# A change to a kernel

A Trainium2 kernel in raw Bass. Each change is traced through the code before it is run; then its result is given, and at the end why.

## The inputs

From the reference program:

~~~python
kernel_name = 'mk_conv_attn_hybrid_d2_conv_nhwc768_r4_7e7bc7'
~~~

The reference program's inputs, by name, type and shape:

~~~text
x: float32 [8, 32, 32, 192]
L0_conv_qkv_w: float32 [192, 576]
L0_conv_qkv_b: float32 [576]
L0_conv_proj_w: float32 [192, 192]
L0_conv_proj_b: float32 [192]
L0_conv_rel_pos_h: float32 [63, 16]
L0_conv_rel_pos_w: float32 [63, 16]
L1_attn_Wq: float32 [192, 192]
L1_attn_bq: float32 [192]
L1_attn_Wk: float32 [192, 192]
L1_attn_bk: float32 [192]
L1_attn_Wv: float32 [192, 192]
L1_attn_bv: float32 [192]
L1_ffn_W1: float32 [16, 192, 192]
L1_ffn_b1: float32 [16, 192]
L1_ffn_W2: float32 [16, 192, 192]
L1_ffn_b2: float32 [16, 192]
L1_ffn_Wg: float32 [16, 192]
L1_ffn_bg: float32 [16]
~~~

## The kernel

This version passes the check below. Parts that the changes do not touch are left out, as marked.

~~~python
from contextlib import ExitStack
import concourse.bass as bass
import numpy as np
from concourse import mybir
F32 = mybir.dt.float32
F16 = mybir.dt.float16
I32 = mybir.dt.int32
ALU = mybir.AluOpType
ACT = mybir.ActivationFunctionType
AX = mybir.AxisListType
P = 128
B, HI, WI, C = 8, 32, 32, 192
# ... lines 13 to 25 left out
ROUNDS = T // PAIR
# ... lines 27 to 35 left out
def attention(nc, name, rel, scale, QK, RL, RLH, VN, OD, onehot_dram, head, early=None):
# ... lines 37 to 43 left out
    UNITS = GH * KT
# ... lines 45 to 49 left out
    with ExitStack() as ctx:
        def sb(n, shape, dt):
            return ctx.enter_context(nc.sbuf_tensor(f"{name}_{n}", shape, dt))
        def sem(n):
            return ctx.enter_context(nc.semaphore(f"{name}_{n}"))
        if rel:
            A = [[sb(f"qrows{i}_{c}", [KR, GH, L], F16) for c in range(NA)] for i in range(2)]
            K = [sb(f"krows{i}", [KR, GH, L], F16) for i in range(2)]
            AM = [head.AM, [sb(f"qmax1_{h}", [P, 2, L], F16) for h in range(2)]]
        else:
            A = [[sb(f"qrows{i}", [KR, GH, L], F16)] for i in range(2)]
            K = [sb(f"krows{i}", [KR, GH, L], F16) for i in range(2)]
            AM = [head.AM, [sb("qmax1", [P, 2, L], F16)] * 2]
        KM = [head.KM, sb("kmax1", [P, 2, L], F16)]
        V = [sb(f"v{i}", [P, KT, GH, VW], F32) for i in range(2)]
        PT = sb("probs", [P, 2, GH, 512], F32)
# ... lines 66 to 70 left out
        psS = ctx.enter_context(nc.psum_tensor(f"{name}_psS", [P, 4, 512], F32))
        psR = ctx.enter_context(nc.psum_tensor(f"{name}_psR", [P, 3, 512], F32))
        psO = ctx.enter_context(nc.psum_tensor(f"{name}_psO", [P, 512], F32))
# ... lines 74 to 94 left out
        NROW = NA
# ... lines 96 to 153 left out
        def _(pool):
# ... lines 155 to 168 left out
            def load_max_terms(s, buf, r, n):
                of = slice(64 * r + HD * n, 64 * r + HD * n + HD)
# ... lines 171 to 209 left out
            def step(s, u, last):
                for blk in range(BLK):
                    pool.wait_ge(pvdone, s * PVS + blk + 2)
                    nc.gpsimd.sem_inc(paced, 1)
                    if not last:
                        load_maxima(s + 2, u, blk)
                    load(s + 1, 1 - u, blk)
# ... lines 217 to 261 left out
            def step(i, u, jobs, base, first, last):
                s = 2 * i + u
                more = not (last and u == 1)
                if early is not None and u == 0 and not first:
                    early.tokens(sp, (i - 1) * early.per, ROUNDS * PAIR // P - (ITERS - 2) * early.per if last else early.per)
                for blk in range(BLK):
                    if rel and blk % KT < KT - 2:
                        rel_rows(s, u, blk + 2)
                    if early is not None and first and blk % 5 == 3:
                        sp.wait_ge(pvdone, s * PVS + blk + 2)
                        early.weights(sp, u, blk // 5)
                    if early is not None and last and u == 0 and blk == 6:
                        for qh in range(QH):
                            sp.wait_ge(stored[qh], 16 + 16 * 2 * NG)
                    if early is not None and last and u == 0 and blk in range(6, 12):
                        sp.wait_ge(pvdone, s * PVS + blk + 2)
                        early.attn(sp, OD, blk - 6)
                    if blk == 4 and not (first and u == 0):
                        store(s - 1, 1, base, back_number(jobs, u, -1, 1))
                    if blk == KT + 4:
                        store(s, 0, base, back_number(jobs, u, 0, 0))
                if more:
                    row_of_maxima(1 - u, base + rows_number(jobs, u) + 4)
                else:
                    store(s, 1, base, back_number(jobs, u, 0, 1))
# ... lines 287 to 296 left out
        def _(pe):
            def job(jn, j, base, slot, free, buf, halves, rows):
                pe.wait_ge(ring_free, base + free)
                if j[0] == "max":
# ... lines 301 to 303 left out
                    mm = nc.tensor.matmul(psR[:, slot, :], AM[b][half][at, p, P * qt:P * qt + P],
                                          KM[b][at, p, 512 * half:512 * half + 512], start=True, stop=True)
                elif j[0] == "rows":
                    pe.wait_ge(maxed, rows + 1)
                    mm = nc.tensor.transpose(psR[0:UNITS, slot, 0:P], MC[:, :], ident[:, :])
                else:
                    pe.wait_ge(otc, halves + QH * j[1] + j[2] + 2)
                    for qt in range(4):
                        mm = nc.tensor.transpose(psR[:, slot, P * qt:P * qt + P],
                                                 OT[:, j[2], P * qt:P * qt + P], ident[:, :])
                mm.then_inc(ring_full, 1)
            def scores_pair(buf, kt, qh, pair, n, pairs):
                pe.wait_ge(exped, pairs + n + 1)
                for j in range(2):
                    keys, queries = slice(P * kt, P * kt + P), slice(512 * qh, 512 * qh + 512)
                    h = 2 * pair + j
                    mm = nc.tensor.matmul(psS[:, (2 * n + j) % 4, :], K[buf][:, h, keys], A[buf][kt % NA][:, h, queries],
                                          start=True, stop=True)
                mm.then_inc(scores, 1)
            def pv(buf, blk, blks, halves):
# ... lines 324 to 327 left out
                for h in range(GH):
                    mm = nc.tensor.matmul(psO[VS * h:VS * h + VW, :], V[buf][:, kt, h, :], PT[:, blk % 2, h, :],
                                          start=(kt == 0), stop=(kt == KT - 1))
                mm.then_inc(pvdone, 1)
            def step(i, u, jobs, base, first, last, slot, free):
                s = 2 * i + u
                blks, halves = s * BLK, s * QH
                pe.wait_ge(mrow, s * (16 * NROW) + 16 * NROW)
                pe.wait_ge(loaded[u], i * (16 * NLOAD) + 16 * NLOAD)
                for blk in range(BLK):
                    kt, qh = blk % KT, blk // KT
                    if blk == MAXBLK and not last:
                        pe.wait_ge(loadedm[u], i * (16 * NLOADM) + 32 * NLOADM)
                    if rel and kt >= 2:
                        pe.wait_ge(relrow[blk % 2], s * (16 * NREL) + 16 * (3 * qh + kt // 2))
                    js = jobs[u][blk]
                    def some(part):
                        for jn, j in part:
                            job(jn, j, base, slot(jn), free(jn), u, halves, s + 1)
                    def last_pv():
                        if blk >= 1:
                            pv(u, blk - 1, blks, halves)
                        elif not (first and u == 0):
                            pv(1 - u, BLK - 1, blks - BLK, halves - QH)
                    scores_pair(u, kt, qh, 0, 2 * blk, 2 * blks)
                    scores_pair(u, kt, qh, 1, 2 * blk + 1, 2 * blks)
                    some(js[:2])
                    last_pv()
                    some(js[2:])
                if last and u == 1:
                    pv(u, BLK - 1, blks, halves)
                    for jn, j in jobs[u][BLK]:
                        job(jn, j, base, slot(jn), free(jn), u, halves, s + 1)
# ... lines 361 to 380 left out
        def _(act):
# ... lines 382 to 389 left out
            def step(i, u, first, last, before):
                s = 2 * i + u
                for n in range(2 * BLK):
                    blk, pair = n // 2, n % 2
                    act.wait_ge(scores, s * SCORES + n + 1)
                    act.wait_ge(pvdone, s * PVS + blk + 1)
                    b0 = 2 * n % 4
                    nc.scalar.activation(PT[:, blk % 2, 2 * pair:2 * pair + 2, :], psS[:, b0:b0 + 2, :], ACT.Exp,
                                         scale=scale).then_inc(exped, 1)
                    if n == 1 and not (first and u == 0):
                        copy_out(s - 1, 1, before(u - 1, 1))
                    if n == 2 * KT + 1:
                        copy_out(s, 0, before(u, 0))
                if last and u == 1:
                    copy_out(s, 1, before(u, 1))
# ... lines 405 to 428 left out
        def _(dve):
# ... lines 430 to 432 left out
            def job(jn, j, base, slot, buf, steps):
# ... lines 434 to 442 left out
                elif j[0] == "rows":
                    if steps is not None:
                        dve.wait_ge(mrow, steps * (16 * NROW) + 16 * NROW)
                    nc.vector.tensor_scalar(MT[:, :], psR[0:UNITS, slot, 0:P], -1.0 / MAXSCALE, None, ALU.mult)\
                        .then_inc(ring_free, 1)
                else:
# ... lines 449 to 451 left out
                    nc.vector.reciprocal(RC[:, :, :], o[:, :, HD:HD + 1]).then_inc(recips, 1)
                    dve.wait_ge(recips, half + 1)
                    dve.wait_ge(stored[qh], steps * 16 + (16 * j[1] + 16))
                    nc.vector.tensor_tensor(OS[:, qh, :, :], o[:, :, 0:HD], RC[:, :, :].to_broadcast([P, 4 * GH, HD]),
                                            ALU.mult).then_inc(ring_free, 1)
            for n, j in enumerate(FIRST):
                job(n, j, 0, first_slot(n), 0, None)
            def step(i, u, jobs, base, slot):
                for js in jobs[u]:
                    for jn, j in js:
                        job(jn, j, base, slot(jn), u, 2 * i + u)
# ... lines 463 to 469 left out
def attention_pairs(nc, name, scale, QK, VN, OD, onehot_dram, head, early):
    TERMS = ((0, 0), (0, 1), (1, 0))
    R = len(TERMS) * HD
    PAIRS = GH // 2
    BLK = QH * KT
    UNITS = GH * KT
# ... lines 476 to 484 left out
    with ExitStack() as ctx:
        def sb(n, shape, dt):
            return ctx.enter_context(nc.sbuf_tensor(f"{name}_{n}", shape, dt))
        def sem(n):
            return ctx.enter_context(nc.semaphore(f"{name}_{n}"))
        A = [head.A, sb("qrows1", [P, PAIRS, L], F16)]
        K = [head.K, sb("krows1", [P, PAIRS, L], F16)]
        V = [sb(f"v{i}", [P, KT, GH, VW], F32) for i in range(2)]
        PT = sb("probs", [P, 2, GH, 512], F32)
        MX = sb("halfmax", [P, UNITS, 2], F32)
        MC = sb("rowmax", [P, UNITS], F32)
# ... lines 496 to 500 left out
        psR = ctx.enter_context(nc.psum_tensor(f"{name}_psR", [P, RING, 1024], F32))
        psS = ctx.enter_context(nc.psum_tensor(f"{name}_psS", [P, BANKS, 512], F32))
        psO = ctx.enter_context(nc.psum_tensor(f"{name}_psO", [P, 512], F32))
# ... lines 504 to 520 left out
        NROW = 16 * GH
# ... lines 522 to 579 left out
            def step(s, u, first):
                for blk in range(BLK):
                    if blk == 0 and not first:
                        pool.wait_ge(scores, s * SCORES + 1)
                        nc.gpsimd.sem_inc(paced, 1)
                        head.load_step(pool, s + 1, A[1 - u], K[1 - u], loaded[1 - u])
                    if blk in (6, 8):
                        pool.wait_ge(pvdone, s * PVS + blk + 2)
                        nc.gpsimd.sem_inc(paced, 1)
                        load_values(s + 1, 1 - u, blk // 2 - 3)
# ... lines 590 to 596 left out
        def _(sp):
            def row_of_maxima(buf, qh, unit):
                sp.wait_ge(exped, unit + 1)
                for h in range(GH):
                    row, of = 64 * (h // 2) + R, slice(KT // QH * h, KT // QH * h + KT // QH)
                    sp.dma_start(A[buf][row:row + 1, h % 2, 512 * qh:512 * qh + 512].rearrange("o (t q) -> o t q", q=P),
                                 MT[of, qh, :]).then_inc(mrow, 16)
# ... lines 604 to 609 left out
            for i in range(2):
                for r in range(2):
                    row = 64 * r + R
                    sp.dma_start(K[i][row:row + 1, :, :], onehot_dram[REL:REL + 1, :].rearrange("k (o t) -> k o t", o=1)
                                 .to_broadcast([1, PAIRS, L])).then_inc(const_dma, 16)
            head.wait_projected(sp)
            row_of_maxima(0, 0, 0)
            def step(i, u, jobs, base, first, last):
                s = 2 * i + u
                more = not (last and u == 1)
                for blk in range(BLK):
                    if blk == TOKENS and u == 0 and not first:
                        sp.wait_ge(pvdone, s * PVS + blk + 2)
                        early.tokens(sp, (i - 1) * early.per, ROUNDS * PAIR // P - (ITERS - 2) * early.per if last else early.per)
                    if blk == NEXT + 1:
                        row_of_maxima(u, 1, s * SCORES + place(NEXT, GH) + 1)
                    if blk == AHEAD + 1 and more:
                        row_of_maxima(1 - u, 0, s * SCORES + place(AHEAD, GH) + 1)
                    if first and blk % 5 == 3:
                        sp.wait_ge(pvdone, s * PVS + blk + 2)
                        early.weights(sp, u, blk // 5)
                    if last and u == 0 and blk == 6:
                        for qh in range(QH):
                            sp.wait_ge(stored[qh], 16 + 16 * 2 * NG)
                    if last and u == 0 and blk in range(6, 12):
                        sp.wait_ge(pvdone, s * PVS + blk + 2)
                        early.attn(sp, OD, blk - 6)
                    if blk == 4 and not (first and u == 0):
                        store(s - 1, 1, base, number_of(jobs, u, ("back", -1, 1)))
                    if blk == KT + 4:
                        store(s, 0, base, number_of(jobs, u, ("back", 0, 0)))
                if not more:
                    store(s, 1, base, number_of(jobs, u, ("back", 0, 1)))
# ... lines 643 to 652 left out
        def _(pe):
            def job(n, j, base, slot, buf, halves):
                pe.wait_ge(ring_free, base + n + 1)
                if j[0] == "max":
                    qh, t, pair, kh, _ = max_of(j[1])
                    b, q = (buf + j[2]) % 2, 512 * qh + P * t
                    for r in range(2):
                        of = slice(64 * r, 64 * r + R)
                        mm = nc.tensor.matmul(psR[:, slot, 512 * r:512 * r + 512], A[b][of, pair, q:q + P],
                                              K[b][of, pair, 512 * kh:512 * kh + 512], start=True, stop=True)
                else:
                    pe.wait_ge(otc, halves + QH * j[1] + j[2] + 2)
                    for qt in range(4):
                        mm = nc.tensor.transpose(psR[:, slot, P * qt:P * qt + P],
                                                 OT[:, j[2], P * qt:P * qt + P], ident[:, :])
                mm.then_inc(ring_full, 1)
            def two_scores(s, buf, kt, qh, pair, m, first):
# ... lines 670 to 672 left out
                for r in range(2):
                    of = slice(64 * r, 64 * r + R + 1)
                    nc.tensor.matmul(psS[:, bank(m + r), :], K[buf][of, pair, keys], A[buf][of, pair, queries],
                                     start=True, stop=True).then_inc(scores, 1)
            def row(half, m, combined, free):
# ... lines 678 to 680 left out
                of = slice(UNITS // QH * half, UNITS // QH * half + UNITS // QH)
                nc.tensor.transpose(psS[0:UNITS // QH, bank(m), 0:P], MC[:, of], ident[:, :]).then_inc(scores, 1)
            def pv(s, buf, i, blk, part, end=False):
# ... lines 684 to 690 left out
                for h in range(GH):
                    mm = nc.tensor.matmul(psO[VS * h:VS * h + VW, cols], V[buf][:, kt, h, :],
                                          PT[:, blk % 2, 2 * (h % 2) + h // 2, cols],
                                          start=(kt == 0 and part == 0), stop=(kt == KT - 1 and part == 1))
                if part == 1:
                    mm.then_inc(pvdone, 1)
            def step(i, u, jobs, base, first, last, shift):
                s = 2 * i + u
                end, start = last and u == 1, first and u == 0
                pe.wait_ge(mrow, s * (QH * NROW) + NROW)
                for blk in range(BLK):
                    kt, qh = blk % KT, blk // KT
                    if blk == NEXT and not end:
                        pe.wait_ge(loaded[1 - u], i * NLOAD + (1 + u) * NLOAD)
                    if blk == KT:
                        pe.wait_ge(mrow, s * (QH * NROW) + QH * NROW)
                    def last_values(part):
                        if blk >= 1:
                            pv(s, u, i, blk - 1, part, end)
                        elif not start:
                            pv(s - 1, 1 - u, i + u - 1, BLK - 1, part)
                    for pair in range(PAIRS):
                        two_scores(s, u, kt, qh, pair, place(blk, 2 * pair, end), start)
                        for n, j in jobs[u][blk][:1] if pair == 0 else jobs[u][blk][1:]:
                            job(n, j, base, (n + shift) % RING, u, s * QH)
                        if pair == 0:
                            last_values(0)
                    if blk == NEXT:
                        m = place(blk, GH)
                        row(1, m, 2 * s + 2, s * SCORES + (m + 2 - BANKS))
                    if blk == AHEAD and not end:
                        m = place(blk, GH)
                        row(0, m, 2 * s + 3, s * SCORES + (m + 2 - BANKS))
                    last_values(1)
                if end:
                    pv(s, u, i, BLK - 1, 0, end)
                    pv(s, u, i, BLK - 1, 1, end)
                    for n, j in jobs[u][BLK]:
                        job(n, j, base, (n + shift) % RING, u, s * QH)
# ... lines 730 to 745 left out
        def _(act):
# ... lines 747 to 753 left out
            def row(half, s, m, done):
# ... lines 755 to 757 left out
                nc.scalar.activation(MT[:, half, :], psS[0:UNITS // QH, bank(m), 0:P], ACT.Copy, scale=-1.0 / MAXSCALE).then_inc(exped, 1)
            def step(i, u, first, last, before):
                s = 2 * i + u
                end = last and u == 1
                for blk in range(BLK):
                    for o in range(GH):
                        m = place(blk, o, end)
                        act.wait_ge(scores, s * SCORES + m + 2)
                        if o == 0:
                            act.wait_ge(pvdone, s * PVS + blk + 1)
                        nc.scalar.activation(PT[:, blk % 2, o, :], psS[:, bank(m), :], ACT.Exp, scale=scale)\
                            .then_inc(exped, 1)
                    if blk == NEXT:
                        row(1, s, place(blk, GH), s * (QH * NROW) + NROW)
                    if blk == AHEAD and not end:
                        row(0, s, place(blk, GH), s * (QH * NROW) + 2 * NROW)
                    if blk == 0 and not (first and u == 0):
                        copy_out(s - 1, 1, before(u - 1, 1))
                    if blk == KT:
                        copy_out(s, 0, before(u, 0))
                if end:
                    copy_out(s, 1, before(u, 1))
# ... lines 780 to 806 left out
        def _(dve):
# ... lines 808 to 810 left out
            def job(n, j, base, slot, s):
                dve.wait_ge(ring_full, base + n + 1)
                if j[0] == "max":
# ... lines 814 to 816 left out
                    if j[1] % HALF == HALF - 1:
                        dve.wait_ge(ring_free, base + n + RING + 1)
                        of = slice(UNITS // QH * qh, UNITS // QH * qh + UNITS // QH)
                        nc.vector.tensor_tensor(MC[:, of], MX[:, of, 0], MX[:, of, 1], ALU.max).then_inc(maxed, 1)
                else:
# ... lines 822 to 824 left out
                    nc.vector.reciprocal(RC[:, :, :], o[:, :, HD:HD + 1]).then_inc(recips, 1)
                    dve.wait_ge(recips, half + 1)
                    dve.wait_ge(stored[qh], s * 16 + (16 * j[1] + 16))
                    nc.vector.tensor_tensor(OS[:, qh, :, :], o[:, :, 0:HD], RC[:, :, :].to_broadcast([P, 4 * GH, HD]),
                                            ALU.mult).then_inc(ring_free, 1)
            for n in range(PROLOGUE):
                job(n, ("max", n, 0), 0, n % RING, None)
            def step(i, u, jobs, base, shift):
                for blk in jobs[u]:
                    for n, j in blk:
                        job(n, j, base, (n + shift) % RING, 2 * i + u)
# ... lines 836 to 842 left out
def project(nc, name, first, IN, W, CONST, QK, VN, head, RL=None, RLH=None, ON=None, X2=None):
    NT = PAIR // P
# ... lines 845 to 847 left out
    with ExitStack() as ctx:
        def sb(n, shape, dt=F32):
            return ctx.enter_context(nc.sbuf_tensor(f"{name}_{n}", shape, dt))
        def ps(n, shape):
            return ctx.enter_context(nc.psum_tensor(f"{name}_{n}", shape, F32))
        def sem(n):
            return ctx.enter_context(nc.semaphore(f"{name}_{n}"))
# ... lines 855 to 863 left out
        else:
            O = sb("attn", [P, NT, C])
            XM = sb("xm", [P, NT, C])
        WQK = sb("wqk", [CC, 2, 2 * C])
# ... lines 868 to 874 left out
        BQK = sb("bqk", [P, NCH])
        SC = sb("sc", [P, NCH])
# ... lines 877 to 879 left out
        PROJ = [psV[:, 0, :], psV[:, 1, :], psR[:, 0, :], psR[:, 1, :]]
# ... lines 881 to 919 left out
        else:
            OTs = sb("attnT", [CC, 2, 2, P])
            WP = sb("wproj", [CC, 2, C])
# ... lines 923 to 929 left out
            made = sem("made")
# ... lines 931 to 1035 left out
        def _(pool):
# ... lines 1037 to 1042 left out
            with pool.Fori(0, ROUNDS) as j:
# ... lines 1044 to 1050 left out
                else:
# ... lines 1052 to 1063 left out
                    nc.gpsimd.tensor_tensor(X[:, :, :], X[:, :, :], BP[:, :].rearrange("p (o c) -> p o c", o=1)
                                            .to_broadcast([P, NT, C]), ALU.add).then_inc(xb, 1)
# ... lines 1066 to 1075 left out
        def _(pe):
            pe.wait_ge(wload, NW)
            if not first:
                pe.wait_ge(made, 2)
# ... lines 1080 to 1082 left out
            def turn_attn(i, j):
# ... lines 1084 to 1088 left out
                for c in range(2):
                    mm = nc.tensor.transpose(psQ[0:CC, i % 2, P * c:P * c + P], O[:, i, CC * c:CC * c + CC], ident[:, :])
                mm.then_inc(otp, 1)
            def proj(i, j):
                pe.wait_ge(ots, j * NT + i + 3)
                pe.wait_ge(x2, j * NT + i + 1)
                for c in range(2):
                    mm = nc.tensor.matmul(PROJ[i % 4][:, 0:C], OTs[:, i % 2, c, :], WP[:, c, :], start=(c == 0), stop=(c == 1))
                mm.then_inc(pps, 1)
            def turn_x(i, j):
# ... lines 1099 to 1101 left out
                for c in range(2):
                    mm = nc.tensor.transpose(psR[0:CC, 2 + i % 2, P * c:P * c + P], XM[:, i, CC * c:CC * c + CC],
                                             ident[:, :])
                mm.then_inc(xtp, 1)
            def round_of(j, last):
# ... lines 1107 to 1118 left out
                for m in range(NCH):
                    for q in range(PAIR // 512):
# ... lines 1121 to 1123 left out
                        for c in range(2):
                            mm = nc.tensor.matmul(psQ[:, n % 2, :], WQK[:, c, P * m:P * m + P],
                                                  XN[:, c, 512 * q:512 * q + 512], start=(c == 0), stop=(c == 1))
                        mm.then_inc(qps, 1)
# ... lines 1128 to 1131 left out
                for t in range(NT):
# ... lines 1133 to 1136 left out
                    for c in range(2):
                        mm = nc.tensor.matmul(psV[:, t // 2 % 2, C * (t % 2):C * (t % 2) + C],
                                              XN[:, c, P * t:P * t + P], WV[:, c, :], start=(c == 0), stop=(c == 1))
                    if t % 2 == 1:
                        mm.then_inc(vps, 1)
                if ahead:
                    pe.wait_ge(dchain, (j + 1) * DC + DC)
                if first:
                    for n in range(0, NR, 2):
# ... lines 1146 to 1154 left out
                        for x in range(RX):
                            for i, (part, of) in enumerate(((0, 0), (0, 1), (1, 0))):
                                for side in range(2):
# ... lines 1158 to 1168 left out
                                    mm = nc.tensor.matmul(o[:, :, x, :], table.rearrange("p k h -> p (k h)"),
                                                          q[:, :, xx, :] if hw == 0 else q[:, :, :, xx],
                                                          start=(i == 0), stop=(i == 2))
                                    if x == RX - 1 and i == 2:
                                        mm.then_inc(rps, 1)
# ... lines 1174 to 1180 left out
        def _(act):
# ... lines 1182 to 1189 left out
            with act.Fori(0, ROUNDS) as j:
# ... lines 1191 to 1209 left out
                for m in range(NCH + 1):
                    for q in range(PAIR // 512 if m < NCH else 0):
                        act.wait_ge(qps, j * (4 * NCH) + (n + 1))
                        nc.scalar.activation(QF[:, m, 512 * q:512 * q + 512], psQ[:, n % 2, :], ACT.Identity,
                                             bias=BQK[:, m:m + 1], scale=1.0).then_inc(qf, 1)
# ... lines 1215 to 1217 left out
                    if m > 0:
                        act.wait_ge(qf, j * (4 * NCH) + (4 * m + 2))
                        nc.scalar.activation(HL[0][:, m - 1, :], QF[:, m - 1, :], ACT.Identity,
                                             scale=SC[:, m - 1:m]).then_inc(hi, 1)
# ... lines 1222 to 1230 left out
        def _(dve):
# ... lines 1232 to 1255 left out
            def group_moments(j):
# ... lines 1257 to 1259 left out
                link(j, 5, nc.vector.tensor_tensor(D2[:, :], D[:, :], D[:, :], ALU.mult))
                link(j, 6, nc.vector.tensor_tensor(D2[:, :], D2[:, :], MV[:, :, 1], ALU.add))
            def group_variance(j):
                dve.wait_ge(gps, j * 2 + 2)
                link(j, DC, nc.vector.tensor_scalar(VE[:, :], psR[0:CC, 1, 0:4], EPS, None, ALU.add))
            def group_norm(j):
                dve.wait_ge(rsq, j + 1)
                dve.wait_ge(vt, j * (NT // 2) + 2)
                for k in range(4):
                    c, b = k % 2, k // 2
                    nc.vector.tensor_scalar(XN[:, c, b * L:b * L + L], X[:, c, b * L:b * L + L], GM[:, k:k + 1],
                                            RS[:, k:k + 1], ALU.subtract, ALU.mult).then_inc(xnorm, 1)
            def residual_and_norm(j):
                dve.wait_ge(xb, j + 1)
                for q in range(NT // 4 + 1):
                    tiles = range(4 * q, 4 * q + 4)
                    at = j * (3 * NT // 4) + 3 * q
                    if q < NT // 4:
                        for t in tiles:
                            dve.wait_ge(pps, j * NT + (t + 1))
                            nc.vector.tensor_tensor(X[:, t, :], PROJ[t % 4][:, 0:C], X[:, t, :], ALU.add).then_inc(x2, 1)
# ... lines 1281 to 1290 left out
                        nc.vector.tensor_scalar(VE[:, 4 * q:4 * q + 4], MV[:, 4 * q:4 * q + 4, 1], EPS, None, ALU.add)\
                            .then_inc(st, 1)
                    if q > 0:
                        dve.wait_ge(rsq, j * (NT // 4) + q)
                        for t in range(4 * q - 4, 4 * q):
                            nc.vector.tensor_scalar(XM[:, t, :], X[:, t, :], MV[:, t, 0:1], RS[:, t:t + 1],
                                                    ALU.subtract, ALU.mult).then_inc(xm, 1)
            def low_half(j, m, tokens=slice(0, PAIR)):
                dve.wait_ge(hi, j * NCH + m + 1)
                dve.wait_ge(qkst, j * 192 + 16)
                half = nc.vector.scalar_tensor_tensor(HL[1][:, m, tokens], QF[:, m, tokens], SC[:, m:m + 1],
                                                      HL[0][:, m, tokens], ALU.mult, ALU.subtract)
# ... lines 1303 to 1306 left out
            def round_of(j, last):
# ... lines 1308 to 1316 left out
                for n in range(NT // 2):
# ... lines 1318 to 1323 left out
                    for t in range(2):
                        ins = nc.vector.tensor_tensor(
                            VT[:, b, :, kt + t, :, 0:HD],
                            psV[:, n % 2, C * t:C * t + C].rearrange("p (g h d) -> p g h d", g=NG, h=GH),
                            BV2[:, C * t:C * t + C].rearrange("p (g h d) -> p g h d", g=NG, h=GH), ALU.add)
# ... lines 1329 to 1358 left out
NTILE = T // P + E_N
CM = C + 2
EMPTY = 1 << 20
def route(nc, name, early, ON, WG, BG, X3, TR, IXA, ready):
    NT = PAIR // P
    EPS = 1e-5
    with ExitStack() as ctx:
        def sb(n, shape, dt=F32):
            return ctx.enter_context(nc.sbuf_tensor(f"{name}_{n}", shape, dt))
        def ps(n, shape):
            return ctx.enter_context(nc.psum_tensor(f"{name}_{n}", shape, F32))
        def sem(n):
            return ctx.enter_context(nc.semaphore(f"{name}_{n}"))
        XR = early.X
        Os = [early.O, sb("attn", [P, 2, NG, KT, GH * HD])]
        XT = sb("xT", [CC, 2, PAIR])
# ... lines 1375 to 1380 left out
        WS = sb("wgSums", [P, E_N])
        MS = sb("meanPart", [P, NT, E_N])
        LG = sb("logits", [P, NT, E_N])
        LM = sb("top", [P, NT, 1])
        EQ = sb("isTop", [P, NT, E_N])
        OH = sb("chosen", [P, ROUNDS, NT, E_N])
        PRE = [sb(f"chosenUpTo{i}", [P, NT, E_N]) for i in range(2)]
        RUN = sb("chosenBefore", [P, E_N])
        DESC = sb("descending", [P, NT, E_N])
        PW = sb("ranks", [P, NT, E_N])
        RK = sb("rank", [P, NT, 1])
# ... lines 1392 to 1408 stand in the diff
        NTe = sb("tilesOf", [E_N, 1])
        NTi = sb("tilesOfInt", [E_N, 1], I32)
        NTB = sb("tilesOfWide", [E_N, P])
        UPTO = sb("upto", [E_N, E_N])
        END = sb("tileEnds", [P, E_N])
        GE = sb("past", [P, E_N])
        JP = sb("tileNumber", [P, 1])
        TL = sb("tileList", [P, 1])
        psT = ps("psT", [P, 4, 512])
        psL = ps("psL", [P, 2, 512])
        psK = ps("psK", [P, 512])
        psC = ps("psC", [P, 512])
        made = sem("made")
        wload = sem("wload")
# ... lines 1423 to 1429 stand in the diff
        x3st = sem("x3st")
        nm = sem("nm")
        ch = sem("ch")
        xtp = sem("xtp")
        xts = sem("xts")
        lg = sem("lg")
        rk = sem("rk")
        fin = sem("fin")
        rsq = sem("rsq")
# ... lines 1439 to 1445 stand in the diff
        @block.sync
        def _(sp):
            def load_attn(r):
                for b in range(2):
                    for g in range(NG):
                        sp.dma_start(Os[r % 2][:, b, g, :, :], ON[r * (2 * NG) + (b * NG + g)])\
                          .then_inc(oload[r % 2], 16)
            sp.dma_start(WGs[:], WG.rearrange("(c p) n -> p c n", p=CC)).then_inc(wload, 16)
            sp.dma_start(BGs[:, :], BG.rearrange("(o n) -> o n", o=1).to_broadcast([P, E_N])).then_inc(wload, 16)
            load_attn(1)
# ... lines 1456 to 1463 left out
            sp.wait_ge(x3st, ROUNDS * 16)
        @block.gpsimd
        def _(pool):
            make_identity(nc, pool, ident, made)
            nc.gpsimd.memset(ONE[:, :], 1.0).then_inc(made, 1)
            pool.wait_ge(made, 3)
            nc.gpsimd.affine_select(out=TRI[:, :], in_=ONE[:, :], compare_op=ALU.is_gt, fill=0.0, base=0,
                                    pattern=[[1, P]], channel_multiplier=-1).then_inc(made, 1)
            nc.gpsimd.affine_select(out=UPTO[:, :], in_=ONE[0:E_N, 0:E_N], compare_op=ALU.is_ge, fill=0.0, base=0,
                                    pattern=[[1, E_N]], channel_multiplier=-1).then_inc(made, 1)
# ... lines 1474 to 1481 stand in the diff
            nc.gpsimd.memset(RUN[:, :], 0.0).then_inc(made, 1)
            nc.gpsimd.memset(HALF[:, :, :], -0.5).then_inc(made, 1)
            pool.wait_ge(made, NMADE)
            def add_attention(r):
                pool.wait_ge(early.xl, early.XDONE)
                pool.wait_ge(oload[r % 2], r // 2 * 96 + 96)
                for b in range(2):
                    x = XR[:, NT * r + KT * b:NT * r + KT * b + KT, 0:C].rearrange("p t (g c) -> p t g c", g=NG)
                    ins = nc.gpsimd.tensor_tensor(x, x, Os[r % 2][:, b].rearrange("p g t c -> p t g c"), ALU.add)
                ins.then_inc(x3, 1)
# ... lines 1492 to 1504 left out
            nc.gpsimd.memset(ready.XT[CC:CC + 1], 1.0).then_inc(ready.made, 1)
            pool.wait_ge(ready.made, 1)
            nc.gpsimd.memset(ready.HT[CC:CC + 1], 1.0).then_inc(ready.made, 1)
            pool.wait_ge(ready.made, 2)
            nc.gpsimd.memset(ready.XG[:, :, :], 0.0).then_inc(ready.made, 1)
        @block.tensor
        def _(pe):
            pe.wait_ge(made, 3)
            pe.wait_ge(wload, 32)
            for c in range(2):
                mm = nc.tensor.matmul(psC[:, 0:E_N], ONE[0:CC, :], WGs[:, c, :], start=(c == 0), stop=(c == 1))
            mm.then_inc(wsum, 1)
            def logits(r):
                pe.wait_ge(x3, r + 1)
                for t in range(NT):
# ... lines 1520 to 1522 left out
                    for c in range(2):
                        at = 2 * P * (t % 2) + P * c
                        mm = nc.tensor.transpose(psT[0:CC, t // 2 % 4, at:at + P], XR[:, NT * r + t, CC * c:CC * c + CC],
                                                 ident[:, :])
                    if t % 2 == 1:
                        mm.then_inc(xtp, 1)
# ... lines 1529 to 1531 left out
                for t in range(NT):
                    for c in range(2):
                        mm = nc.tensor.matmul(psL[:, r % 2, E_N * t:E_N * t + E_N], XT[:, c, P * t:P * t + P], WGs[:, c, :],
                                              start=(c == 0), stop=(c == 1))
                mm.then_inc(lg, 1)
            def ranks(r):
                pe.wait_ge(made, NMADE)
# ... lines 1539 to 1541 left out
                pe.wait_ge(ch, r * CH + (11 + NPRE))
                nc.tensor.matmul(psK[:, 0:NT * E_N], ONE[:, :], PRE[NPRE % 2][:, :, :].rearrange("p t e -> p (t e)"),
                                 start=False, stop=True).then_inc(rk, 1)
            logits(0)
            for r in range(ROUNDS):
                if r + 1 < ROUNDS:
                    logits(r + 1)
                ranks(r)
            pe.wait_ge(ch, ROUNDS * CH)
            nc.tensor.matmul(psC[0:E_N, 0:1], RUN[:, :], ONE[:, 0:1], start=True, stop=True).then_inc(fin, 1)
            pe.wait_ge(fin, 5)
# ... lines 1553 to 1564 stand in the diff
        def _(act):
            def place_tokens(r):
                act.wait_ge(ch, r * CH + CH)
                for t in range(NT):
# ... lines 1569 to 1578 stand in the diff
                    act.wait_ge(xtp, r * (NT // 2) + (n + 1))
                    for t in range(2):
                        a = nc.scalar.copy(XT[:, :, P * (2 * n + t):P * (2 * n + t + 1)],
                                           psT[0:CC, n % 4, 2 * P * t:2 * P * t + 2 * P]
                                           .rearrange("p (c t) -> p c t", c=2))
                    a.then_inc(xts, 1)
                if r >= 2:
                    place_tokens(r - 2)
            for r in range(ROUNDS - 2, ROUNDS):
                place_tokens(r)
        @block.vector
        def _(dve):
            dve.wait_ge(early.xl, early.XDONE)
            def normalise(r):
                X, at = XR[:, tiles(r), :], r * NM
                if r == 0:
                    dve.wait_ge(oload[0], 96)
                    for b in range(2):
                        x = X[:, KT * b:KT * b + KT, 0:C].rearrange("p t (g c) -> p t g c", g=NG)
                        ins = nc.vector.tensor_tensor(x, x, Os[0][:, b].rearrange("p g t c -> p t g c"), ALU.add)
# ... lines 1599 to 1611 left out
                nc.vector.tensor_scalar(VE[:, :, :], MV[:, :, 1:2], EPS, None, ALU.add).then_inc(nm, 1)
            def choose(r):
# ... lines 1614 to 1620 left out
                link(nc.vector.tensor_tensor(MS[:, :, :], X[:, :, C:C + 1].to_broadcast(wide),
                                             WS[:, :].rearrange("p (o e) -> p o e", o=1).to_broadcast(wide), ALU.mult))
                dve.wait_ge(lg, r + 1)
                link(nc.vector.tensor_tensor(LG[:, :, :], psL[:, r % 2, 0:NT * E_N].rearrange("p (t e) -> p t e", e=E_N),
                                             MS[:, :, :], ALU.subtract))
                dve.wait_ge(rsq, r + 1)
                link(nc.vector.tensor_tensor(LG[:, :, :], LG[:, :, :], X[:, :, C + 1:C + 2].to_broadcast(wide), ALU.mult))
                link(nc.vector.tensor_tensor(LG[:, :, :], LG[:, :, :],
                                             BGs[:, :].rearrange("p (o e) -> p o e", o=1).to_broadcast(wide), ALU.add))
                link(nc.vector.tensor_reduce(LM[:, :, :], LG[:, :, :], AX.X, ALU.max))
                link(nc.vector.tensor_tensor(EQ[:, :, :], LG[:, :, :], LM[:, :, :].to_broadcast([P, NT, E_N]),
                                             ALU.is_equal))
                link(nc.vector.tensor_tensor(EQ[:, :, :], EQ[:, :, :], DESC[:, :, :], ALU.mult))
                link(nc.vector.tensor_reduce(LM[:, :, :], EQ[:, :, :], AX.X, ALU.max))
                link(nc.vector.tensor_tensor(OH[:, r, :, :], DESC[:, :, :], LM[:, :, :].to_broadcast([P, NT, E_N]),
                                             ALU.is_equal))
                link(nc.vector.tensor_copy(PRE[0][:, 0, :], RUN[:, :]))
                link(nc.vector.tensor_copy(PRE[0][:, 1:NT, :], OH[:, r, 0:NT - 1, :]))
                for k in range(NPRE):
                    old, new, d = PRE[k % 2], PRE[(k + 1) % 2], 1 << k
                    nc.vector.tensor_copy(new[:, 0:d, :], old[:, 0:d, :])
                    link(nc.vector.tensor_tensor(new[:, d:NT, :], old[:, d:NT, :], old[:, 0:NT - d, :], ALU.add))
                link(nc.vector.tensor_tensor(RUN[:, :], PRE[NPRE % 2][:, NT - 1, :], OH[:, r, NT - 1, :], ALU.add))
                dve.wait_ge(rk, r + 1)
                link(nc.vector.tensor_tensor(PW[:, :, :], psK[:, 0:NT * E_N].rearrange("p (t e) -> p t e", e=E_N),
                                             OH[:, r, :, :], ALU.mult))
                link(nc.vector.tensor_reduce(RK[:, :, :], PW[:, :, :], AX.X, ALU.add))
# ... lines 1648 to 1650 left out
                link(nc.vector.scalar_tensor_tensor(NLO[:, r, :], HI128[:, NT * r:NT * r + NT, 0], float(P), RK[:, :, 0],
                                                    ALU.mult, ALU.subtract))
# ... lines 1653 to 1658 left out
            dve.wait_ge(made, NMADE)
# ... lines 1660 to 1664 left out
            def step(at, ins):
                ins.then_inc(fin, 1)
                dve.wait_ge(fin, at)
            dve.wait_ge(fin, 1)
            step(2, nc.vector.tensor_scalar(NTi[:, :], psC[0:E_N, 0:1], float(P - 1), None, ALU.add))
            step(3, nc.vector.tensor_scalar(NTi[:, :], NTi[:, :], 7, None, ALU.arith_shift_right))
            step(4, nc.vector.tensor_copy(NTe[:, :], NTi[:, :]))
            step(5, nc.vector.tensor_copy(NTB[:, :], NTe[:, :].to_broadcast([E_N, P])))
            dve.wait_ge(fin, 6)
            step(7, nc.vector.tensor_copy(END[:, :], psK[:, 0:E_N]))
            nc.vector.memset(FT[:, 0:1], 0.0)
            step(8, nc.vector.tensor_copy(FT[:, 1:E_N], END[:, 0:E_N - 1]))
            step(9, nc.vector.tensor_tensor(TW[:, :, :], TW[:, :, :],
                                            FT[:, :].rearrange("p (o e) -> p o e", o=1)
                                            .to_broadcast([P, ROUNDS * NT, E_N]), ALU.mult))
            step(10, nc.vector.tensor_reduce(TN[:, :, :], TW[:, :, :], AX.X, ALU.add))
# ... lines 1681 to 1697 stand in the diff
    LAG = NB - 2
    assert UN % NB == 0
    with ExitStack() as ctx:
        def sb(n, shape, dt=F32):
            return ctx.enter_context(nc.sbuf_tensor(f"{name}_{n}", shape, dt))
        def ps(n, shape):
            return ctx.enter_context(nc.psum_tensor(f"{name}_{n}", shape, F32))
        def sem(n):
            return ctx.enter_context(nc.semaphore(f"{name}_{n}"))
        WA, WB = W
        IX = sb("slots", [P, UN], I32)
        XG, XT, HT, ident, made = ready.XG, ready.XT, ready.HT, ready.ident, ready.made
        XM = sb("xm", [P, 2, C])
# ... lines 1711 to 1732 left out
        def _(pool):
# ... lines 1734 to 1739 left out
            for i in range(1):
                nc.gpsimd.tensor_copy(IX[:, :], IXA[:, bass.ds(i * UN, UN)]).then_inc(ix, 1)
# ... lines 1742 to 1758 left out
        def _(pe):
            pe.wait_ge(made, 3)
            pe.wait_ge(wl, WDONE)
            def turn(dst, src, done):
                for c in range(2):
                    mm = nc.tensor.transpose(dst[0:CC, P * c:P * c + P], src[:, CC * c:CC * c + CC], ident[:, :])
                mm.then_inc(done, 1)
            def layer(dst, xT, w, e, done):
                for c in range(2):
                    k = CC + c
                    mm = nc.tensor.matmul(dst[:, 0:C], xT[0:k, c, :], w[0:k, c, bass.ds(e, 1), :]
                                          .rearrange("p o n -> p (o n)"), start=(c == 0), stop=(c == 1))
                mm.then_inc(done, 1)
# ... lines 1772 to 1796 left out
        def _(act):
# ... lines 1798 to 1800 left out
            act.wait_ge(made, 3)
# ... lines 1802 to 1820 left out
        def _(dve):
# ... lines 1822 to 1825 left out
            for i in range(1):
                n = i * UN
                for k in range(UN + 4):
                    if k < UN:
# ... lines 1830 to 1832 left out
                        nc.vector.tensor_scalar(XM[:, p, :], XG[:, q, 0:C], XG[:, q, C:C + 1], XG[:, q, C + 1:CM],
                                                ALU.subtract, ALU.mult).then_inc(xm, 1)
                    if k >= 4:
# ... lines 1836 to 1838 left out
                        nc.vector.tensor_tensor(Y[:, m % NB, :], psY[:, m % 2, 0:C], XG[:, m % NB, 0:C], ALU.add)\
                            .then_inc(ys, 1)
class Head:
    def __init__(self, nc, ctx, name, rel, QK, RL, RLH, onehot):
        def sb(n, shape, dt):
            return ctx.enter_context(nc.sbuf_tensor(f"{name}_{n}", shape, dt))
        def sem(n):
            return ctx.enter_context(nc.semaphore(f"{name}_{n}"))
        self.rel, self.QK, self.RL, self.RLH, self.onehot = rel, QK, RL, RLH, onehot
        if rel:
            self.AM = [sb(f"qmax0_{h}", [P, 2, L], F16) for h in range(2)]
# ... lines 1850 to 1869 left out
    def load_step(self, pool, s, A, K, done):
        for n, (a, k) in enumerate(((0, 0), (0, 1), (1, 0))):
            for r in range(2):
                of = slice(64 * r + HD * n, 64 * r + HD * n + HD)
                pool.dma_start(A[of, :, :], self.QK[s, a, 0].rearrange("(r p d) t -> r d p t", p=2, r=2)[r]).then_inc(done, 16)
                pool.dma_start(K[of, :, :], self.QK[s, k, 1].rearrange("(r p d) t -> r d p t", p=2, r=2)[r]).then_inc(done, 16)
# ... lines 1876 to 1906 left out
class Ready:
    NB = 10
    def __init__(self, nc, ctx):
        self.XG = ctx.enter_context(nc.sbuf_tensor("e_x", [P, self.NB, CM], F32))
        self.XT = ctx.enter_context(nc.sbuf_tensor("e_xmT", [CC + 1, 2, 2, P], F32))
        self.HT = ctx.enter_context(nc.sbuf_tensor("e_hT", [CC + 1, 2, 2, P], F32))
        self.ident = ctx.enter_context(nc.sbuf_tensor("e_ident", [P, P], F32))
        self.made = ctx.enter_context(nc.semaphore("e_made"))
class Early:
# ... lines 1916 to 1918 left out
    def __init__(self, nc, ctx, X2, weights):
        self.X = ctx.enter_context(nc.sbuf_tensor("f_x", [P, T // P, CM], F32))
        self.W = [ctx.enter_context(nc.sbuf_tensor(f"f_w{i}", [CC + 1, 2, E_N, C], F32)) for i in (1, 2)]
        self.O = ctx.enter_context(nc.sbuf_tensor("f_attn", [P, 2, NG, KT, GH * HD], F32))
# ... lines 1923 to 1931 left out
    def weights(self, sp, i, part):
        w, (wt, bias) = self.W[i], self.given[i]
        if part < 2:
            sp.dma_start(w[0:CC, part], wt.rearrange("(c p) e n -> c p e n", p=CC)[part]).then_inc(self.wl, 16)
        else:
            sp.dma_start(w[CC:CC + 1, 1], bias.rearrange("(o e) n -> o e n", o=1)).then_inc(self.wl, 16)
def hybrid_block(nc, a, out):
# ... lines 1939 to 1957 left out
    with ExitStack() as ctx:
# ... lines 1959 to 1964 left out
        IXA = ctx.enter_context(nc.sbuf_tensor("f_slotsAll", [P, NTILE], I32))
# ... lines 1966 to 2011 left out
~~~

## The check

Each version is built for the chip and then run in the instruction-level simulator with its race detector on. The run must end, and the outputs must be finite and agree with the reference within bounds. A version can fail by a data race, a semaphore race, a deadlock, NaN or inf, wrong values, a read of memory that it has not written, or a refusal by the build. The simulator fills memory that was never written with NaN and refuses most reads of bytes that still belong to an earlier tile.

## Change 1, to the kernel above

~~~diff
--- before.py
+++ after.py
@@ -1392,17 +1392,18 @@
         RKI = sb("rankInt", [P, NT], I32)
         HI128 = sb("rankTile", [P, ROUNDS * NT, 1])
         NLO = sb("minusRankInTile", [P, ROUNDS, NT])
-        ID1 = sb("tokenIdsFrom1", [P, ROUNDS * NT])
-        NID1 = sb("minusTwiceTokenIds", [P, ROUNDS * NT])
+        ROW1 = sb("rowFrom1", [P, 1])
+        NROW = sb("minusTwiceRow", [P, 1])
+        TILE = sb("tokenTile", [P, ROUNDS * NT, 1], F16)
         UP128 = sb("upTo128", [P, P])
         UPNT = sb("upToTiles", [P, NTILE])
-        LT = sb("tokenAtOffset", [P, ROUNDS * NT, P])
+        LT = sb("rowAtOffset", [P, ROUNDS * NT, P], F16)
+        AT = [sb(f"tileOneAndTokenTile{i}", [P, NT, 2, NTILE], F16) for i in range(2)]
         FT = sb("firstTile", [P, E_N])
         TW = OH[:, :, :, :].rearrange("p r t e -> p (r t) e")
         TN = sb("tileOf", [P, ROUNDS * NT, 1])
-        AT = [o[:, :, :, :, :].rearrange("p b g t c -> p (b g t c)")[:, 0:2 * NT * NTILE]
-              .rearrange("p (t n) -> p t n", n=NTILE) for o in Os]
-        GONE = sb("unfilled", [P, NTILE])
+        GONE, INV, KF = (x[:, :, :].rearrange("p t e -> p (t e)")[:, 0:NTILE] for x in (MS, PW, LG))
+        KI = sb("tokenTileOfInt", [P, NTILE], I32)
         TRI = sb("before", [P, P])
         ONE = sb("ones", [P, P])
         ident = ready.ident
@@ -1423,7 +1424,7 @@
         squared = sem("squared")
         placed = sem("placed")
         tiled = sem("tiled")
-        gathered = sem("gathered")
+        used = sem("used")
         oload = [early.ol, sem("oload")]
         wsum = sem("wsum")
         x3 = sem("x3")
@@ -1439,7 +1440,7 @@
         NPRE = NT.bit_length() - 1
         CH = 18 + NPRE
         NM = 4
-        NMADE = 13
+        NMADE = 14
         def tiles(r):
             return slice(NT * r, NT * r + NT)
         block = ctx.enter_context(nc.Block())
@@ -1474,8 +1475,9 @@
             exact = dict(allow_small_or_imprecise_dtypes=True)
             nc.gpsimd.iota(DESC[:, :, :], [[0, NT], [-1, E_N]], base=E_N, channel_multiplier=0, **exact)\
                 .then_inc(made, 1)
-            nc.gpsimd.iota(ID1[:, :], [[P, ROUNDS * NT]], base=1, channel_multiplier=1, **exact).then_inc(made, 1)
-            nc.gpsimd.iota(NID1[:, :], [[-2 * P, ROUNDS * NT]], base=-2, channel_multiplier=-2, **exact).then_inc(made, 1)
+            nc.gpsimd.iota(ROW1[:, :], [[0, 1]], base=1, channel_multiplier=1, **exact).then_inc(made, 1)
+            nc.gpsimd.iota(NROW[:, :], [[0, 1]], base=-2, channel_multiplier=-2, **exact).then_inc(made, 1)
+            nc.gpsimd.iota(TILE[:, :, 0], [[1, ROUNDS * NT]], base=0, channel_multiplier=0, **exact).then_inc(made, 1)
             nc.gpsimd.iota(UP128[:, :], [[1, P]], base=0, channel_multiplier=0, **exact).then_inc(made, 1)
             nc.gpsimd.iota(UPNT[:, :], [[1, NTILE]], base=0, channel_multiplier=0, **exact).then_inc(made, 1)
             nc.gpsimd.iota(JP[:, :], [[0, 1]], base=0, channel_multiplier=1, **exact).then_inc(made, 1)
@@ -1553,12 +1555,12 @@
             nc.tensor.matmul(psK[:, 0:E_N], NTB[:, :], UPTO[:, :], start=True, stop=True).then_inc(fin, 1)
             for r in range(ROUNDS):
                 pe.wait_ge(placed, r + 1)
-                pe.wait_ge(tiled, r + 1)
+                pe.wait_ge(tiled, 2 * r + 2)
                 for t in range(NT):
                     k = r * NT + t
-                    mm = nc.tensor.matmul(psT[:, 0, 0:NTILE], LT[:, k, :], AT[r // 2][:, NT * (r % 2) + t, :],
+                    mm = nc.tensor.matmul(psT[:, 0, 0:2 * NTILE], LT[:, k, :], AT[r % 2][:, t, :, :].rearrange("p z n -> p (z n)"),
                                           start=(k == 0), stop=(k == ROUNDS * NT - 1))
-            mm.then_inc(gathered, 1)
+                mm.then_inc(used, 1)
             pe.wait_ge(fin, 13)
             nc.tensor.transpose(psC[0:1, 0:P], TL[:, :], ident[:, :]).then_inc(fin, 1)
         @block.scalar
@@ -1569,10 +1571,8 @@
                     a = nc.scalar.activation(LT[:, r * NT + t, :], UP128[:, :], ACT.Square, bias=NLO[:, r, t:t + 1], scale=1.0)
                 a.then_inc(squared, 1)
                 act.wait_ge(squared, r + 1)
-                for t in range(NT):
-                    k = r * NT + t
-                    a = nc.scalar.activation(LT[:, k, :], LT[:, k, :], ACT.Relu, bias=ID1[:, k:k + 1], scale=NID1[:, k:k + 1])
-                a.then_inc(placed, 1)
+                of = LT[:, r * NT:r * NT + NT, :]
+                nc.scalar.activation(of, of, ACT.Relu, bias=ROW1[:, 0:1], scale=NROW[:, 0:1]).then_inc(placed, 1)
             act.wait_ge(made, NMADE)
             for r in range(ROUNDS):
                 for n in range(NT // 2):
@@ -1681,17 +1681,30 @@
             step(11, nc.vector.tensor_tensor(TN[:, :, :], TN[:, :, :], HI128[:, :, :], ALU.add))
             for r in range(ROUNDS):
                 of = slice(NT * r, NT * r + NT)
-                nc.vector.tensor_tensor(AT[r // 2][:, NT * (r % 2):NT * (r % 2) + NT, :],
-                                        TN[:, of, :].to_broadcast([P, NT, NTILE]),
+                at = AT[r % 2]
+                if r >= 2:
+                    dve.wait_ge(used, r - 1)
+                nc.vector.tensor_tensor(at[:, :, 0, :], TN[:, of, :].to_broadcast([P, NT, NTILE]),
                                         UPNT[:, :].rearrange("p (o n) -> p o n", o=1).to_broadcast([P, NT, NTILE]),
                                         ALU.is_equal).then_inc(tiled, 1)
+                dve.wait_ge(tiled, 2 * r + 1)
+                nc.vector.tensor_tensor(at[:, :, 1, :], at[:, :, 0, :], TILE[:, of, :].to_broadcast([P, NT, NTILE]),
+                                        ALU.mult).then_inc(tiled, 1)
             step(12, nc.vector.tensor_scalar(GE[:, :], END[:, :], JP[:, :], None, ALU.is_le))
             step(13, nc.vector.tensor_reduce(TL[:, :], GE[:, :], AX.X, ALU.add))
             dve.wait_ge(fin, 14)
             step(15, nc.vector.tensor_scalar(TR[:, :], psC[0:1, 0:P], float(E_N - 1), None, ALU.min))
-            dve.wait_ge(gathered, 1)
-            step(16, nc.vector.tensor_scalar(GONE[:, :], psT[:, 0, 0:NTILE], 0.0, float(EMPTY), ALU.is_equal, ALU.mult))
-            step(17, nc.vector.scalar_tensor_tensor(IXA[:, :], psT[:, 0, 0:NTILE], -1.0, GONE[:, :], ALU.add, ALU.add))
+            dve.wait_ge(used, ROUNDS)
+            one, ks = psT[:, 0, 0:NTILE], psT[:, 0, NTILE:2 * NTILE]
+            nc.vector.tensor_scalar(GONE[:, :], one, 0.0, float(EMPTY), ALU.is_equal, ALU.mult)
+            step(16, nc.vector.tensor_scalar(INV[:, :], one, 1.0, None, ALU.max))
+            step(17, nc.vector.reciprocal(INV[:, :], INV[:, :]))
+            step(18, nc.vector.tensor_tensor(KF[:, :], ks, INV[:, :], ALU.mult))
+            step(19, nc.vector.tensor_scalar(KI[:, :], KF[:, :], 0.25, None, ALU.add))
+            step(20, nc.vector.tensor_copy(KF[:, :], KI[:, :]))
+            step(21, nc.vector.tensor_scalar(KF[:, :], KF[:, :], float(P), -1.0, ALU.mult, ALU.add))
+            step(22, nc.vector.tensor_tensor(KF[:, :], KF[:, :], one, ALU.add))
+            step(23, nc.vector.tensor_tensor(IXA[:, :], KF[:, :], GONE[:, :], ALU.add))
 def experts(nc, name, X3, W, wl, WDONE, TLs, IXA, OUT, ready):
     UN = NTILE
     NB = ready.NB
~~~

### Trace

1. Hunks in order.
   - SBUF: `ID1`, `NID1` become `ROW1`, `NROW` `[P, 1]` and `TILE` F16. `LT` becomes F16. `AT` becomes two own F16 tensors `[P, NT, 2, NTILE]` instead of views of `Os`. `GONE, INV, KF` become views of `MS, PW, LG`. `KI` I32 is new.
   - Semaphore `gathered` becomes `used`; `NMADE` goes 13 to 14.
   - Pool: three iotas replace two.
   - PE: waits `tiled` at `2 * r + 2`, N doubles to `2 * NTILE` in psT bank 0, and `used` rises per round.
   - ACT: one Relu per round over `[P, NT, 128]`.
   - DVE: two writes per round into `AT`, a wait on `used`, then a decode chain with `fin` up to 23.

2. Sizes. XR holds T // P tiles. With B = 8 and 1024 tokens each, T = 8192, so there are 64 tiles; the KT-sized halves give NT = 16, ROUNDS = 4. `assert UN % NB == 0` with NB = 10 restricts `NTILE = 64 + E_N` (for instance E_N = 16 gives 80). With 80, `LT` shrinks from 32768 to 16384 B per partition, `AT` adds 2 × 5120 B, and `KI` offsets the removed `GONE`. The total falls, so space is not an issue. The views need NT*E_N >= NTILE: 256 >= 80 holds, and 96 >= 70 would hold for E_N = 6.

3. Does `made` still add up? The printed passing code has identity plus ONE reaching 3, then TRI 4, UPTO 5, DESC 6, ID1 7, NID1 8, UP128 9, UPNT 10, JP 11, RUN 12, HALF 13. One more iota gives 14 = `NMADE`. The readers `act.wait_ge(made, NMADE)` and `dve.wait_ge(made, NMADE)` stand before the first read of `ROW1`, `NROW` and `TILE`. `TILE` goes to 63, exact in F16, and `**exact` permits the small dtype.

4. ACT values. Square writes (x - rank in tile)^2 into F16. The largest is about 127^2 = 16129, rounded in F16 but finite and nonzero; zero stays zero and one stays one. Relu takes (p+1) - 2(p+1)*sq: for sq = 0 this is p+1 <= 128, exact; for sq >= 1 it is at most -(p+1), giving 0. The in-place Relu reads all 16 tiles, and `act.wait_ge(squared, r + 1)` is met by the last Square on the FIFO engine, so each earlier Square has finished. Scale and bias no longer depend on k, so one instruction of 2048 elements serves all tiles.

5. DVE loop. r = 0: the first write raises `tiled` to 1, `dve.wait_ge(tiled, 1)`, and the second write raises it to 2. r = 1 waits 3, ends at 4. r = 2 first waits `used >= 1`, then `tiled` 5, ends at 6. r = 3 waits `used >= 2`, then 7, ends at 8. Could r = 2 overwrite AT[0] while PE reads it? `mm.then_inc(used, 1)` sits on round 0's last matmul, and the Trainium skill's TensorE page says matmuls complete in program order, so used = 1 covers all 16. The same argument covers AT[1] with used = 2. Only DVE increments `tiled` and only PE increments `used`, so no wait can be met by a rival increment.

6. Can the new DVE wait close a cycle? PE round 0 needs `fin` at 5 (met before DVE's step 7), its own increment to 6, `placed` 1 and `tiled` 2. `placed` comes from ACT, which needs only `ch` and `made`. DVE at r = 2 has already issued `tiled` 1 to 4. PE's `wait_ge(fin, 13)` comes after all four rounds, while DVE reaches steps 12 and 13 after its own loop. PE round 3 needs `tiled` 8, and DVE gets there with `used` 2. No cycle exists.

7. PE operands. Both sides are F16, as in the attention score matmuls. `AT[r % 2][:, t, :, :]` flattens contiguously to 160 columns, within 512 and one bank. `start=(k == 0)` and `stop` at k = 63 form a single group covering both halves. Is bank 0 of psT still being copied by ACT when it is overwritten? `logits(3)` reads `XT`, and `lg` feeds `choose(3)`. The final `wait_ge(ch, ROUNDS * CH)` precedes this group. The logits of round 3 depend on ACT's copies; the exact `xts` wait lines are left out and are not in the diff. DVE reads bank 0 only after `used` = 4, while PE's later transpose goes to psC.

8. Lifetime of `MS`, `PW`, `LG`: the printed uses are in `choose`, on DVE. DVE has passed `wait_ge(fin, 1)`, which follows PE's wait for all of `ch`. DVE's later printed steps through 15 do not read them. Dropping the alias onto `Os` removes a constraint on attention loads.

9. Decode of a filled slot: exactly one token contributes, so `one` = p+1 and `ks` = (p+1)*k <= 128*63 = 8064, exact in fp32. Does the reciprocal's rounding break k? ks * INV is k with an error near 1e-5, plus 0.25 converts to k under truncation or rounding to nearest. Then 128k - 1 + (p+1) = 128k + p, the same id as the old ID1 - 1. Unfilled: `one` = 0, INV = 1, ks = 0, KI = 0, KF = -1, plus `EMPTY`: identical to the old value, with no division by zero.

10. Order inside the chain. Every step from 16 to 23 waits on its own `fin`: PE gives 14, DVE 15 to 23. `GONE` carries no increment; it is read at step 23. Step 16 follows it on DVE, whose queue the Trainium skill describes as strict FIFO. Its read is separated by seven completed Vector instructions and waits. `memset(FT[:, 0:1])` before step 8 has the same shape, with step 9 as reader. Each two-tensor instruction has at most one PSUM input: `ks` with `INV`, `KF` with `one`. Outputs are all SBUF.

11. Does a consumer depend on the old last value, 17? The printed reader of `IXA` is `tensor_copy(IX[:, :], IXA...)` in `experts`, outside route's Block. Any other wait on `fin` or `gathered` on lines left out cannot be seen; none printed exists.

12. Weighing: no count, range or lifetime fails. The riskiest new access is the overwrite of `AT[r % 2]` at r = 2 and 3, closed by `dve.wait_ge(used, r - 1)`. Next is the integer decode, closed by the 0.25 offset. The forecast is that the version passes.

Verdict before the run: it passes the check (chance of passing: 90 in 100).

### Result

The version passed the check. It also gave the right result on a Trainium2 chip.

## Why change 1 passed

A near version was refused by the build:

~~~text
AssertionError: ran out of SBUF while allocating tensor r_inverse (dt.float32[128, 80]); need 320B, have 192B (base=229152, top=229344)
  line 2021, in kernel: hybrid_block(nc, aps, out)
  line 1980, in hybrid_block: route(nc, "r", early, O2, a["wg"], a["bg"], X3, TR, IXA, ready)
  line 1406, in route: INV = sb("inverse", [P, NTILE])
  line 1367, in sb: return ctx.enter_context(nc.sbuf_tensor(f"{name}_{n}", shape, dt))
~~~

From that version to this one (the hunks that bear on the fault; 2 others are left out):

~~~diff
--- before.py
+++ after.py
@@ -1399,11 +1399,9 @@
         UPNT = sb("upToTiles", [P, NTILE])
         LT = sb("rowAtOffset", [P, ROUNDS * NT, P], F16)
-        AT = sb("tileOneAndTokenTile", [P, ROUNDS * NT, 2, NTILE], F16)
+        AT = [sb(f"tileOneAndTokenTile{i}", [P, NT, 2, NTILE], F16) for i in range(2)]
         FT = sb("firstTile", [P, E_N])
         TW = OH[:, :, :, :].rearrange("p r t e -> p (r t) e")
         TN = sb("tileOf", [P, ROUNDS * NT, 1])
-        GONE = sb("unfilled", [P, NTILE])
-        INV = sb("inverse", [P, NTILE])
-        KF = sb("tokenTileOf", [P, NTILE])
+        GONE, INV, KF = (x[:, :, :].rearrange("p t e -> p (t e)")[:, 0:NTILE] for x in (MS, PW, LG))
         KI = sb("tokenTileOfInt", [P, NTILE], I32)
         TRI = sb("before", [P, P])
@@ -1561,7 +1559,7 @@
                 for t in range(NT):
                     k = r * NT + t
-                    mm = nc.tensor.matmul(psT[:, 0, 0:2 * NTILE], LT[:, k, :], AT[:, k, :, :].rearrange("p z n -> p (z n)"),
+                    mm = nc.tensor.matmul(psT[:, 0, 0:2 * NTILE], LT[:, k, :], AT[r % 2][:, t, :, :].rearrange("p z n -> p (z n)"),
                                           start=(k == 0), stop=(k == ROUNDS * NT - 1))
-            mm.then_inc(gathered, 1)
+                mm.then_inc(used, 1)
             pe.wait_ge(fin, 13)
             nc.tensor.transpose(psC[0:1, 0:P], TL[:, :], ident[:, :]).then_inc(fin, 1)
@@ -1684,9 +1682,12 @@
             for r in range(ROUNDS):
                 of = slice(NT * r, NT * r + NT)
-                nc.vector.tensor_tensor(AT[:, of, 0, :], TN[:, of, :].to_broadcast([P, NT, NTILE]),
+                at = AT[r % 2]
+                if r >= 2:
+                    dve.wait_ge(used, r - 1)
+                nc.vector.tensor_tensor(at[:, :, 0, :], TN[:, of, :].to_broadcast([P, NT, NTILE]),
                                         UPNT[:, :].rearrange("p (o n) -> p o n", o=1).to_broadcast([P, NT, NTILE]),
                                         ALU.is_equal).then_inc(tiled, 1)
                 dve.wait_ge(tiled, 2 * r + 1)
-                nc.vector.tensor_tensor(AT[:, of, 1, :], AT[:, of, 0, :], TILE[:, of, :].to_broadcast([P, NT, NTILE]),
+                nc.vector.tensor_tensor(at[:, :, 1, :], at[:, :, 0, :], TILE[:, of, :].to_broadcast([P, NT, NTILE]),
                                         ALU.mult).then_inc(tiled, 1)
             step(12, nc.vector.tensor_scalar(GE[:, :], END[:, :], JP[:, :], None, ALU.is_le))
~~~

The tightest resource is SBUF. The near version kept `AT` whole, `[P, ROUNDS * NT, 2, NTILE]` in F16: 64 × 2 × 80 × 2 = 20480 B per partition. It also gave `GONE`, `INV` and `KF` 320 B each. The message stops at `INV = sb("inverse", [P, NTILE])`: 320 B needed, 192 B left.

This version keeps two `AT` buffers of 5120 B, which frees 10240 B. It views the three vectors inside `MS`, `PW` and `LG`, which frees 960 B more. The views alone would not do (not run): `KI` would end at 229152, and `TRI` needs 512 B of the remaining 192. The rule that live tensors must fit below `top` comes from the message.

The saving makes rounds 2 and 3 reuse a buffer. `dve.wait_ge(used, r - 1)` holds each overwrite until the last matmul of round r - 2 has completed. The Trainium skill's TensorE page states that matmuls complete in program order, so that increment covers all 16. The views are safe because the printed uses of `MS`, `PW` and `LG` end in `choose`, and DVE writes them again only after those uses, on the far side of `dve.wait_ge(fin, 1)`. Both protections follow from the code; no run removes either wait.

The trace in hindsight. The forecast was right. Step 6 says that ACT needs only `ch` and `made`, which leaves out its printed waits on `xtp` and on its own `squared`; PE's `logits` calls raise `xtp` before the gather rounds, so no cycle follows.

Step 2 decided the space question: `LT` falls by 16384 B and the two `AT` buffers add 10240 B, so the total drops. Steps 5 and 8 closed the buffer reuse and the views. Step 2 inferred `NTILE` = 80 partly from left-out shapes, and the message's `float32[128, 80]` confirms it.

Step 7 on the `xts` waits and step 11 on other readers of `fin` or `gathered` rested on left-out lines. The pass shows no fault there. The matching outputs, in the simulator and on the chip, also settle step 9's doubt about the reciprocal and the 0.25 offset for the tested inputs.

To carry over. When an aliased buffer becomes its own allocation, add up the bytes per partition first. If it is then cut to two alternating buffers, check that the writer of round r waits for the last reader of round r - 2.
